# A change to a kernel

A Trainium2 kernel in Tile for eight cores. Each change is traced through the code before it is run; then its result is given, and at the end why.

## The inputs

From the reference program:

~~~python
kernel_name = 'mk_conv_preact_d4_conv_nchw2048_r4_1588b6'
~~~

The reference program's inputs, by name, type and shape, before any split over the cores:

~~~text
x: bfloat16 [4, 512, 16, 32]
L0_conv_gate_w: bfloat16 [8, 512]
L0_conv_w1: bfloat16 [8, 1024, 512]
L0_conv_w2: bfloat16 [8, 512, 1024]
L0_conv_w3: bfloat16 [8, 1024, 512]
L1_conv_w3: bfloat16 [512, 1, 3]
L1_conv_w7: bfloat16 [512, 1, 7]
L1_conv_w15: bfloat16 [512, 1, 15]
L1_conv_w_mix: bfloat16 [32, 96]
L2_conv_w3: bfloat16 [512, 1, 3]
L2_conv_w7: bfloat16 [512, 1, 7]
L2_conv_w15: bfloat16 [512, 1, 15]
L2_conv_w_mix: bfloat16 [32, 96]
L3_conv_w3: bfloat16 [512, 1, 3]
L3_conv_w7: bfloat16 [512, 1, 7]
L3_conv_w15: bfloat16 [512, 1, 15]
L3_conv_w_mix: bfloat16 [32, 96]
~~~

## The kernel

This version passes the check below.

~~~python
import contextlib
import numpy as np
import concourse.bass as bass
from concourse import mybir
from concourse.libnrt import PhysicalAddress, get_dma_mask_from_physical, logical_to_physical_core_id
BF = mybir.dt.bfloat16
F32 = mybir.dt.float32
I32 = mybir.dt.int32
U32 = mybir.dt.uint32
ALU = mybir.AluOpType
ACT = mybir.ActivationFunctionType
AX = mybir.AxisListType
GROUPS = [list(range(8))]
NT = 2048
D = 512
F = 1024
W = 96
TL = 32
CAP = 640
LEAD = 128
HP = LEAD + CAP
TAPS = (3, 7, 15)
JB = (2, 3, 5)
JU = (6, 10, 18)
J4 = (8, 12, 20)
NN = 76
NH = 12
NTOK = 304
NWARM = 4
NW1 = 4
def input_shard_spec():
    return {}
def _consts():
    p = np.arange(128)
    cb = np.zeros((128, 512), np.float32)
    cb[:, 0:128] = np.eye(128)
    cb[:, 128:256] = (p[:, None] > p[None, :])
    cb[:, 256:384] = 1.0
    cb[:, 384:512] = p[None, :]
    cf = np.zeros((128, 193), np.float32)
    cf[80:, 136] = 1.0
    cf[:, 0:128] = (p[:, None] // 16 == p[None, :] // 16) / 16.0
    cf[:, 128:136] = np.arange(8)[None]
    cf[:, 137:193] = -(np.arange(8)[None, :] > np.arange(7)[:, None]).astype(np.float32).reshape(1, 56)
    return cb, cf
def kernel(tc, ins, outs, dbg=None):
    nc = tc.nc
    V, S, PE, GP, SY = nc.vector, nc.scalar, nc.tensor, nc.gpsimd, nc.sync
    xin = ins["x"][:, :, :, :].rearrange("b t h d -> (b t) (h d)")
    cbn, cfn = _consts()
    import ml_dtypes
    btab = nc.inline_tensor(cbn.astype(ml_dtypes.bfloat16), name="btab")
    ftab = nc.inline_tensor(cfn, name="ftab")
    import ml_dtypes
    hm = np.zeros((8, 128, NN), np.float32)
    hm[0::2, :, 0:NH] = 1e28
    htab = nc.inline_tensor(hm.reshape(8, 128 * NN).astype(ml_dtypes.bfloat16), name="htab")
    with contextlib.ExitStack() as es:
        cp = es.enter_context(tc.sbuf_pool(name="cp", bufs=1))
        wk = es.enter_context(tc.sbuf_pool(name="wk", bufs=2))
        ps = es.enter_context(tc.psum_pool(name="ps", bufs=2))
        pid_s = SY.partition_id()
        pid_v = V.partition_id()
        ET = mybir.EngineType
        es.enter_context(tc.manual_schedule(engines={ET.PE, ET.Activation, ET.DVE, ET.Pool, ET.SP}))
        def evac(eng, out, in_):
            (S.copy if eng == "S" else V.tensor_copy)(out=out, in_=in_)
        x_own = cp.tile([128, 3, D], BF, name="x_own")
        SY.dma_start(x_own[:, 1:3, :], xin[bass.ds(pid_s * 256, 256), :].rearrange("(b p) d -> p b d", p=128))
        perm = cp.tile([128, 128], BF, name="perm")
        cb = cp.tile([128, 512], BF, name="cb")
        S.dma_start(cb[:], btab[:, :])
        cf = cp.tile([128, 193], F32, name="cf")
        S.dma_start(cf[:], ftab[:, :])
        gate = cp.tile([8, D], BF, name="gate")
        SY.dma_start(gate[:], ins["L0_conv_gate_w"][:, :])
        ident, tri, ones, iot = (cb[:, 128 * i:128 * i + 128] for i in range(4))
        gsum = cf[:, 0:128]
        iota8 = cf[:, 128:136]
        junk = cp.tile([128, 512], BF, name="junk")
        V.memset(junk[:], 0.0)
        xc = [cp.tile([128, HP], BF, name=f"xc{c}", tag=("Sel", "xd", "sq", "T12")[c]) for c in range(4)]
        for c in range(4):
            V.memset(xc[c][:].bitcast(F32), 0.0)
        mhalf = cp.tile([128, 4], F32, name="mhalf")
        V.memset(mhalf[:], -0.5)
        mine = cp.tile([128, 8], F32, name="mine")
        V.memset(mine[:], 0.0)
        V.memset(mine[:, bass.ds(pid_v, 1)], 1.0)
        onesn = cp.tile([128, 128], BF, name="onesn")
        GP.memset(onesn[:], 1.0 / 8192.0)
        epst = cp.tile([128, 1], F32, name="epst")
        GP.memset(epst[:], 1e-5)
        actw = wk.tile([128, 1], F32, name="actw")
        S.activation(out=actw[:], in_=mhalf[:, 0:1], func=ACT.Silu)
        w1r = cp.tile([128, 8, D], BF, name="w1r", tag="rawA")
        w32r = cp.tile([128, 2, 4096], BF, name="w32r", tag="rawBC")
        w3r = w32r[:, 0].rearrange("p (b d) -> p b d", b=8)
        w2r = w32r[:, 1].rearrange("p (b f) -> p b f", b=4)
        for w_, nm in ((w1r[:], "L0_conv_w1"), (w3r, "L0_conv_w3")):
            for h in range(2):
                SY.dma_start(w_[:, 4 * h:4 * h + 4, :], ins[nm][bass.ds(pid_s, 1), 512 * h:512 * h + 512, :].rearrange("o (b p) d -> p (o b) d", p=128))
        SY.dma_start(x_own[:, 0, :], xin[bass.ds((pid_s * 256 + (NT - 128)) % NT, 128), :])
        wmix = cp.tile([32, 3, 96], BF, name="wmix")
        traw = cp.tile([128, 3, 100], BF, name="traw")
        ROFF = (0, 12, 40)
        SOFF = (0, 24, 64)
        for l in range(3):
            SY.dma_start(wmix[:, l, :], ins[f"L{l+1}_conv_w_mix"][:, :])
            for s, k in enumerate(TAPS):
                SY.dma_start(traw[:, l, ROFF[s]:ROFF[s] + 4 * k].rearrange("p (h k) -> p h k", k=k), ins[f"L{l+1}_conv_w{k}"][:, :, :].rearrange("(h p) o k -> p h (o k)", p=128))
        def late_loads():
            SY.dma_start(hold[:], xs[1][0:1, 1, 7, :])
            SY.dma_start(w2r, ins["L0_conv_w2"][bass.ds(pid_s, 1), :, :].rearrange("o (b p) f -> p (o b) f", p=128))
            SY.dma_start(hbig[:], htab[bass.ds(pid_s, 1), :].rearrange("o (p f) -> (o p) f", p=128))
        hold = cp.tile([1, W], BF, name="hold")
        hbig = cp.tile([128, NN], BF, name="hbig")
        xs = [cp.tile([128, 2, 8, W], BF, name=f"xs{z}", tag=f"xs{z}") for z in range(2)]
        xr = [cp.tile([128, 2, 8, W], BF, name=f"xr{z}", tag=f"xr{z}") for z in range(2)]
        cnts = cp.tile([128, 8], BF, name="cnts")
        cnta = cp.tile([128, 8, 8], BF, name="cnta")
        ccx = tc.collective(replica_groups=GROUPS, shared_outs=[xr[0][:], xr[1][:], cnta[:]], sems=5)
        cc = ccx.__enter__()
        RP = cp.tile([128, 4, 3, 136], BF, name="RP")
        GP.memset(RP[:], 0.0)
        Ts = {}
        TAGS = {(1, 0): "w3T", (1, 1): "w2T", (2, 0): "xs0", (2, 1): "w1T", (2, 2): "rawBC"}
        def t_alloc(l, s, eng=GP):
            T = Ts[l, s] = cp.tile([128, 16, J4[s], 32], BF, name=f"T{l}{s}", tag=TAGS.get((l, s), f"T{l}{s}"))
            eng.memset(T[:, :, 0:2, :], 0.0)
        def warm(n, w=512):
            wup = ps.tile([128, 512], F32, name="wup", tag="Y")
            for _ in range(n):
                PE.matmul(wup[:, 0:w], lhsT=junk[:, 0:128], rhs=junk[:, 0:w], start=True, stop=True)
        for a in range(4):
            V.tensor_copy(out=perm[:, 32 * a:32 * a + 32], in_=cb[:, 32 * (3 - a):32 * (3 - a) + 32])
        warm(8)
        t_alloc(0, 2)
        gT = cp.tile([128, 4, 8], BF, name="gT")
        sg = cp.tile([128, 8], F32, name="sg")
        mrn = cp.tile([128, 3, 3], F32, name="mrn")
        Mk = cp.tile([128, 3, 8], BF, name="Mk")
        Wg = cp.tile([128, 3, 8], F32, name="Wg")
        def gating(bs, first):
            n = len(bs)
            sl_ = slice(bs[0], bs[0] + n)
            def t(name, shape, dt=F32):
                return wk.tile([128, n] + shape, dt, name=f"{name}{n}", bufs=1)
            xtp = ps.tile([128, 8, 128], BF, name="xtp", tag="Y")
            for i, b in enumerate(bs):
                for c in range(4):
                    PE.transpose(xtp[:, i * 4 + c, :], x_own[:, b, 128 * c:128 * c + 128], ident)
            xT = wk.tile([128, 8, 128], BF, name="xT", bufs=1)
            me = t("me", [2])
            if first:
                gtp = ps.tile([128, 4, 8], BF, name="gtp", tag="sm")
                for c in range(4):
                    PE.transpose(gtp[:, c, :], gate[:, 128 * c:128 * c + 128], ident[0:8, 0:8])
                scr = wk.tile([128, D], BF, name="scr", bufs=1)
                S.activation(out=scr[:], in_=x_own[:, 2, :], func=ACT.Copy, scale=1.0 / D, accum_out=me[:, 1, 0:1])
                S.activation(out=scr[:], in_=x_own[:, 2, :], func=ACT.Square, scale=D ** -0.5, accum_out=me[:, 1, 1:2])
            for i in range(n):
                S.copy(out=xT[:, 4 * i:4 * i + 4, :], in_=xtp[:, 4 * i:4 * i + 4, :])
            st6 = t("st6", [6])
            mv = t("mv", [2])
            V.bn_stats(out=st6[:, 0, :], in_=x_own[:, bs[0], :])
            V.bn_aggr(out=mv[:, 0, :], in_=st6[:, 0, :])
            V.tensor_copy(out=me[:, 0:1, 0], in_=mv[:, 0:1, 0])
            V.tensor_tensor(out=me[:, 0:1, 1], in0=mv[:, 0:1, 0], in1=mv[:, 0:1, 0], op=ALU.mult)
            V.tensor_tensor(out=me[:, 0:1, 1], in0=me[:, 0:1, 1], in1=mv[:, 0:1, 1], op=ALU.add)
            if first:
                V.tensor_copy(out=gT[:], in_=gtp[:])
            yield
            gps = ps.tile([128, 2 * n], F32, name="gps", tag="sm")
            PE.matmul(gps[:], lhsT=gsum, rhs=me[:].rearrange("p b k -> p (b k)"), start=True, stop=True)
            gm = t("gm", [2])
            V.tensor_copy(out=gm[:].rearrange("p b k -> p (b k)"), in_=gps[:])
            var = t("var", [])
            V.tensor_tensor(out=var[:], in0=gm[:, :, 0], in1=gm[:, :, 0], op=ALU.mult)
            V.tensor_scalar(out=mrn[:, sl_, 0], in0=gm[:, :, 0], scalar1=-1.0, scalar2=None, op0=ALU.mult)
            V.scalar_tensor_tensor(out=var[:], in0=gm[:, :, 1], scalar=1e-5, in1=var[:], op0=ALU.add, op1=ALU.subtract)
            GP.tensor_tensor(out=mrn[:, sl_, 1], in0=var[:], in1=mhalf[:, 0:n], op=ALU.pow)
            if not first:
                yield
            else:
                GP.tensor_tensor(out=mrn[:, sl_, 2], in0=mrn[:, sl_, 0], in1=mrn[:, sl_, 1], op=ALU.mult)
                sgp = ps.tile([128, 8], F32, name="sgp", tag="sm")
                for c in range(4):
                    PE.matmul(sgp[:], lhsT=ones, rhs=gT[:, c, :], start=(c == 0), stop=(c == 3))
                V.tensor_copy(out=sg[:], in_=sgp[:])
                wpiece(w1r, w1T, 0, 0, "S")
            lg = ps.tile([128, 3, 8], F32, name="lg", tag="sm")
            for i in range(n):
                for c in range(4):
                    PE.matmul(lg[:, i, :], lhsT=xT[:, i * 4 + c, :], rhs=gT[:, c, :], start=(c == 0), stop=(c == 3))
            m8 = t("m8", [8])
            ix = t("ix", [8], U32)
            lc = t("lc", [8])
            for i, b in enumerate(bs):
                V.scalar_tensor_tensor(out=lc[:, i, :], in0=sg[:], scalar=mrn[:, b, 0:1], in1=lg[:, i, :], op0=ALU.mult, op1=ALU.add)
            for i, b in enumerate(bs):
                V.max(out=m8[:, i, :], in_=lc[:, i, :])
            for i, b in enumerate(bs):
                V.max_index(out=ix[:, i, :], in_max=m8[:, i, :], in_values=lc[:, i, :])
            yield
            tk = t("tk", [2, 8])
            V.tensor_tensor(out=tk[:], in0=iota8.unsqueeze(1).unsqueeze(1).broadcast_to([128, n, 2, 8]), in1=ix[:, :, 0:2].unsqueeze(3).broadcast_to([128, n, 2, 8]), op=ALU.is_equal)
            V.tensor_tensor(out=Mk[:, sl_, :], in0=tk[:, :, 0, :], in1=tk[:, :, 1, :], op=ALU.add)
            yield
            if not first:
                V.tensor_tensor(out=mrn[:, sl_, 2], in0=mrn[:, sl_, 0], in1=mrn[:, sl_, 1], op=ALU.mult)
            yield
            dd = t("dd", [])
            V.tensor_tensor(out=dd[:], in0=m8[:, :, 0], in1=m8[:, :, 1], op=ALU.subtract)
            V.tensor_tensor(out=dd[:], in0=dd[:], in1=mrn[:, sl_, 1], op=ALU.mult)
            yield
            th = t("th", [])
            S.activation(out=th[:], in_=dd[:], func=ACT.Tanh, scale=0.5)
            yield
            gw = t("gw", [2])
            for k in range(2):
                V.tensor_scalar(out=gw[:, :, k], in0=th[:], scalar1=0.5 - k, scalar2=0.5, op0=ALU.mult, op1=ALU.add)
            V.tensor_tensor(out=tk[:], in0=tk[:], in1=gw[:].unsqueeze(3).broadcast_to([128, n, 2, 8]), op=ALU.mult)
            V.tensor_tensor(out=Wg[:, sl_, :], in0=tk[:, :, 0, :], in1=tk[:, :, 1, :], op=ALU.add)
            yield
        w1T = cp.tile([128, 4, F], BF, name="w1T", tag="w1T")
        w3T = cp.tile([128, 4, F], BF, name="w3T", tag="w3T")
        w2T = cp.tile([128, 8, D], BF, name="w2T", tag="w2T")
        def wpiece(wr, wT, h, c2, eng):
            tp = ps.tile([128, 2, 512], BF, name="tpw", tag="A", bufs=4)
            for c in range(2):
                for j in range(4):
                    PE.transpose(tp[:, c, 128 * j:128 * j + 128], wr[:, 4 * h + j, 128 * (2 * c2 + c):128 * (2 * c2 + c) + 128], ident)
            if eng is None:
                return tp
            evac(eng, wT[:, 2 * c2:2 * c2 + 2, 512 * h:512 * h + 512], tp[:])
        def w2piece(i, eng):
            tp = ps.tile([128, 1024], BF, name="tpw2", tag="Y")
            for f in range(2):
                for db in range(4):
                    PE.transpose(tp[:, 512 * f + 128 * db:512 * f + 128 * db + 128], w2r[:, db, 128 * (2 * i + f):128 * (2 * i + f) + 128], ident)
            evac(eng, w2T[:, 2 * i:2 * i + 2, :].rearrange("p f d -> p (f d)"), tp[:])
        G0 = gating([1, 2], True)
        next(G0)
        next(G0)
        xn0 = cp.tile([128, 2, D], BF, name="xn0")
        for b in range(2):
            GP.tensor_scalar(out=xn0[:, b, :], in0=x_own[:, 1 + b, :], scalar1=mrn[:, 1 + b, 1:2], scalar2=mrn[:, 1 + b, 2:3], op0=ALU.mult, op1=ALU.add)
        wpiece(w1r, w1T, 0, 1, "S")
        wpiece(w1r, w1T, 1, 0, "S")
        next(G0)
        SC = ps.tile([128, 3, 8], F32, name="SC", tag="sm")
        PE.matmul(SC[:, 1:3, :], lhsT=tri, rhs=Mk[:, 1:3, :], start=True, stop=False, skip_group_check=True)
        PE.matmul(SC[:, 1, :], lhsT=ones, rhs=Mk[:, 2, :], start=False, stop=True, skip_group_check=True)
        cntp = ps.tile([128, 8], F32, name="cntp", tag="sm")
        for b in (1, 2):
            PE.matmul(cntp[:], lhsT=ones, rhs=Mk[:, b, :], start=(b == 1), stop=(b == 2))
        cnt0 = cp.tile([128, 8], F32, name="cnt0")
        S.activation(out=cnt0[:], in_=cntp[:], func=ACT.Copy, bias=0.5)
        wpiece(w1r, w1T, 1, 1, "S")
        sla = wk.tile([128, 2, 8], F32, name="sla", bufs=1)
        V.tensor_scalar(out=sla[:], in0=Mk[:, 1:3, :], scalar1=1000.0, scalar2=float(W - 1 - 1000), op0=ALU.mult, op1=ALU.add)
        next(G0)
        sl2 = wk.tile([128, 16, 2], BF, name="sl2", bufs=1)
        V.tensor_tensor(out=sl2[:], in0=sla[:].rearrange("p b e -> p (b e)").unsqueeze(2).broadcast_to([128, 16, 2]), in1=SC[:, 1:3, :].rearrange("p b e -> p (b e)").unsqueeze(2).broadcast_to([128, 16, 2]), op=ALU.subtract)
        P = cp.tile([128, 2, 8, W], BF, name="P", tag="P")
        for b in range(2):
            V.tensor_tensor(out=P[:, b].rearrange("p e (x y) -> p e x y", y=2),
                            in0=iot[:, 0:W].rearrange("p (x y) -> p x y", y=2).unsqueeze(1).broadcast_to([128, 8, W // 2, 2]),
                            in1=sl2[:, 8 * b:8 * b + 8, :].unsqueeze(2).broadcast_to([128, 8, W // 2, 2]), op=ALU.is_equal)
        V.tensor_scalar(out=cnts[:], in0=cnt0[:], scalar1=float(1 << 24), scalar2=float(1 << 24), op0=ALU.add, op1=ALU.subtract)
        inc_c = cc.remote_dma_broadcast_einops(cnta[:], cnts[:], remote_sem=cc.sems[4], repeat="R p f -> S p R f")
        if True:
            incs = []
            for c in range(4):
                z, ci = c // 2, c % 2
                dps = [ps.tile([128, 4 * W], F32, name="dp", **(dict(tag="A", bufs=4) if ci else dict(tag="Y"))) for _ in range(2)]
                for b in range(2):
                    for eh in range(2):
                        PE.matmul(dps[eh][:], lhsT=xn0[:, b, 128 * c:128 * c + 128], rhs=P[:, b, 4 * eh:4 * eh + 4, :].rearrange("p e w -> p (e w)"), start=(b == 0), stop=(b == 1))
                for eh in range(2):
                    evac("SV"[eh], xs[z][:, ci, 4 * eh:4 * eh + 4, :], dps[eh][:].rearrange("p (e w) -> p e w", w=W))
                incs.append(cc.remote_dma_broadcast_einops(xr[z][:, ci], xs[z][:, ci], remote_sem=cc.sems[c], rearrange="R P S F -> S P R F"))
            cc.wait_inc(cc.sems[4], inc_c, acquire=[cnta[:]])
            for c in range(4):
                cc.wait_inc(cc.sems[c], incs[c], acquire=[xr[c // 2][:, c % 2]])
        ccx.__exit__(None, None, None)
        sfx = wk.tile([128, 7, 8], F32, name="sfx", bufs=1)
        V.scalar_tensor_tensor(out=sfx[:], in0=cnta[:, :, bass.ds(pid_v, 1)].rearrange("p s o -> p o s").broadcast_to([128, 7, 8]), scalar=float(W),
                               in1=cf[:, 137:193].rearrange("p (d s) -> p d s", d=7), op0=ALU.min, op1=ALU.mult)
        sfr = wk.tile([128, 7], F32, name="sfr", bufs=1)
        V.tensor_reduce(out=sfr[:], in_=sfx[:], axis=AX.X, op=ALU.add)
        qi = cp.tile([128, 7], I32, name="qi")
        V.tensor_scalar(out=qi[:], in0=sfr[:], scalar1=float(HP - 128), scalar2=0.0, op0=ALU.add, op1=ALU.max)
        late_loads()
        for b in range(4):
            for s, K in enumerate(TAPS):
                GP.tensor_copy(out=RP[:, b, :, SOFF[s]:SOFF[s] + 4 * JU[s]].rearrange("p l (h u) -> p l h u", u=JU[s])[:, :, :, b:b + K],
                               in_=traw[:, :, ROFF[s]:ROFF[s] + 4 * K].rearrange("p l (h k) -> p l h k", k=K))
        for h in range(2):
            for c2 in range(2):
                tpl = wpiece(w3r, w3T, h, c2, "SVSS"[2 * h + c2])
        _, qv = nc.values_load_multi_w_load_instructions(qi[0:1, :], engines=(ET.DVE, ET.PE), min_val=0, max_val=HP - 128, skip_runtime_bounds_check_because="qi is clamped at 0 and is HP - 128 less a sum of counts")
        def close_up(c, d):
            V.tensor_copy(out=xc[c][:, 32:HP][:, bass.ds(qv[d], W)] if d < 7 else xc[c][:, HP - W:HP], in_=xr[c // 2][:, c % 2, d, :])
        steps = [[(0, r), (1, r)] for r in range(4)] + [[(0, r), (1, r), (2, r - 4)] for r in range(4, 8)] + [[(2, r), (3, r - 4)] for r in range(4, 8)] + [[(3, r)] for r in range(4, 8)]
        for i, row in enumerate(steps):
            for c, r in row:
                close_up(c, 7 - r)
        wsel = cp.tile([128, 4, 408, 2], BF, name="wsel")
        def taps(h4):
            tp = ps.tile([128, 512], F32, name="tapp", tag="Y")
            for b in range(4):
                PE.matmul(tp[32 * b:32 * b + 32, 0:408], lhsT=ident[:, 32 * h4:32 * h4 + 32], rhs=RP[:, b].rearrange("p l n -> p (l n)"), start=True, stop=True, skip_group_check=True)
            S.copy(out=wsel[:, h4], in_=tp[:, 0:408].unsqueeze(2).broadcast_to([128, 408, 2]))
        wmT = cp.tile([128, 3, 3, 32], BF, name="wmT")
        mp = ps.tile([128, 9, 32], F32, name="mp", tag="sm")
        for i in range(9):
            for b in range(4):
                PE.matmul(mp[32 * b:32 * b + 32, i, :], lhsT=wmix[:, i // 3, 32 * (i % 3):32 * (i % 3) + 32], rhs=ident[0:32, 0:32], start=(i == 0), stop=(i == 8), skip_group_check=True)
        S.copy(out=wmT[:].rearrange("p l i c -> p (l i) c"), in_=mp[:])
        warm(NW1)
        G1 = gating([0], False)
        next(G1)
        rel = cp.tile([128, 3, 8], F32, name="rel")
        late = cp.tile([128, 3, 8], BF, name="late")
        lred = cp.tile([128, 1], F32, name="lred")
        full = cp.tile([128, 1], I32, name="full")
        yr2 = cp.tile([128, 4096], BF, name="yr2", tag="rawA")
        ys2 = cp.tile([128, 4096], BF, name="ys2", tag="w1T")
        YC = ((0, 256), (256, 128), (384, 128))
        ZC = ((0, 0), (0, 1), (1, 0), (2, 0))
        yr, ys = ([t_[:, 8 * c0:8 * (c0 + cw)].rearrange("p (e c) -> p e c", e=8) for c0, cw in YC] for t_ in (yr2, ys2))
        Sel = cp.tile([128, 8, 4, NN], BF, name="Sel", tag="Sel")
        sTb = {1: cp.tile([128, 8, 128], BF, name="sT1", tag="P"), 2: cp.tile([128, 8, 128], BF, name="sT2", tag="xs1"), 0: cp.tile([128, 8, 128], BF, name="sT0")}
        def sel_build(b, e4):
            for e in range(e4 * 4, e4 * 4 + 4):
                V.tensor_scalar(out=sTb[b][:, e, :], in0=iot, scalar1=rel[:, b, e:e + 1], scalar2=Wg[:, b, e:e + 1], op0=ALU.is_equal, op1=ALU.mult)
        def sel_piece(b, e4, eng):
            tp = ps.tile([128, 4, 128], BF, name="tp", tag="A", bufs=4)
            for k in range(4):
                PE.transpose(tp[:, k, :], sTb[b][:, e4 * 4 + k, :], ident)
            n0, n1, t0 = (0, NH, 80) if b == 0 else (NH + 32 * (b - 1), NH + 32 * b, 0)
            evac(eng, Sel[:, e4 * 4:e4 * 4 + 4, :, n0:n1], tp[:, :, t0:].rearrange("p e (n a) -> p e a n", a=4))
        t_alloc(0, 1)
        t_alloc(0, 0)
        cch = tc.collective(replica_groups=GROUPS, shared_outs=[yr2[:]], sems=3)
        ccy = cch.__enter__()
        def t_chunks(l, eng, s, hs=range(16)):
            if (l, s) not in Ts:
                t_alloc(l, s, eng)
            T = Ts[l, s]
            for h in hs:
                r = (16 * s + h) % 3
                o0 = l * 136 + SOFF[s] + (h // 4) * JU[s]
                eng.tensor_tensor(out=T[:, h, 2:, :].rearrange("p u (x y) -> p u x y", y=2),
                                  in0=wsel[:, h % 4, o0:o0 + JU[s], :].unsqueeze(2).broadcast_to([128, JU[s], 16, 2]),
                                  in1=wmT[:, l, r, :].rearrange("p (x y) -> p x y", y=2).unsqueeze(1).broadcast_to([128, JU[s], 16, 2]), op=ALU.mult)
                yield 0.05 + 0.0176 * JU[s]
        def all_chunks(lst):
            for l, s in lst:
                yield from t_chunks(l, V, s)
        chunks = all_chunks([(0, 2), (0, 1), (0, 0), (1, 2)])
        def fill(us):
            while us > 0:
                c = next(chunks, None)
                if c is None:
                    return
                us -= c
        hT = cp.tile([128, 8, HP], BF, name="hT", tag="hT")
        HC = CAP // 2
        SB = [(1, 0), (1, 1), (2, 0), (2, 1), (0, 0), (0, 1)]
        def extra(i):
            if i == 2:
                next(G1)
                for k in (2, 3):
                    list(t_chunks(2, GP, 0, range(k, 16, 4)))
            if i == 3:
                next(G1)
            if i == 4:
                next(G1)
                next(G1)
                V.tensor_scalar(out=Mk[:, 0, :], in0=Mk[:, 0, :], scalar1=cf[:, 136:137], scalar2=None, op0=ALU.mult)
                next(G0)
                next(G1)
            if i == 5:
                next(G0)
                next(G1)
            if i == 6:
                PE.matmul(SC[:, 0, :], lhsT=tri, rhs=Mk[:, 0, :], start=True, stop=True, skip_group_check=True)
                V.tensor_scalar(out=rel[:], in0=SC[:], scalar1=-1.0, scalar2=float(TL + W - 1), op0=ALU.mult, op1=ALU.add)
                V.tensor_tensor(out=rel[:, 0, :], in0=rel[:, 0, :], in1=cnts[:], op=ALU.subtract)
                next(G0)
            if i == 7:
                next(G1)
                V.tensor_scalar(out=late[:, 0, :], in0=rel[:, 0, :], scalar1=0.0, scalar2=None, op0=ALU.is_lt)
                V.tensor_scalar(out=late[:, 1:3, :], in0=rel[:, 1:3, :], scalar1=float(TL), scalar2=None, op0=ALU.is_lt)
                V.tensor_tensor(out=late[:], in0=late[:], in1=Mk[:], op=ALU.mult)
            if i == 14:
                lsum = ps.tile([128, 24], F32, name="lsum", tag="sm")
                PE.matmul(lsum[:], lhsT=ones, rhs=late[:].rearrange("p b e -> p (b e)"), start=True, stop=True)
                tot = wk.tile([128, 8], F32, name="tot", bufs=1)
                V.tensor_reduce(out=tot[:], in_=cnta[:].rearrange("p s e -> p e s"), axis=AX.X, op=ALU.add)
                lall = wk.tile([128, 32], F32, name="lall", bufs=1)
                V.tensor_scalar(out=lall[:, 24:32], in0=tot[:], scalar1=float(CAP), scalar2=None, op0=ALU.is_gt)
                V.tensor_copy(out=lall[:, 0:24], in_=lsum[:])
                V.tensor_reduce(out=lred[:], in_=lall[:], axis=AX.X, op=ALU.add)
                V.tensor_copy(out=full[:], in_=lred[:])
            if i < 2:
                taps(i + 2)
            if 4 <= i < 8:
                w2piece(i - 4, "S")
            if 8 <= i < 14:
                sel_build(*SB[i - 8])
            if i == 4:
                list(t_chunks(2, GP, 2))
            if 2 <= i < 8:
                fill(0.5)
        def up(pp, f, hh, c, i):
            PE.matmul(pp[i][:], lhsT=(w1T, w3T)[i][:, c, 128 * f:128 * f + 128], rhs=xc[c][:, LEAD + HC * hh:LEAD + HC * hh + HC], start=(c == 0), stop=(c == 3))
        ahead = [[ps.tile([128, HC], F32, name=f"pp{i}", tag="A", bufs=4) for i in range(2)] for _ in range(2)]
        for c in range(4):
            for hh in range(2):
                for i in range(2):
                    up(ahead[hh], 0, hh, c, i)
            if c < 2:
                taps(c)
                list(t_chunks(2, GP, 0, range(c, 16, 4)))
        for f in range(8):
            for hh in range(2):
                pp = ahead[hh] if f == 0 else [ps.tile([128, HC], F32, name=f"pp{i}", tag="A", bufs=4) for i in range(2)]
                if f:
                    for i in range(2):
                        for c in range(4):
                            up(pp, f, hh, c, i)
                sl = wk.tile([128, HC], BF, name="sl", bufs=3)
                S.activation(out=sl[:], in_=pp[0][:], func=ACT.Silu)
                V.tensor_tensor(out=hT[:, f, LEAD + hh * HC:LEAD + hh * HC + HC], in0=sl[:], in1=pp[1][:], op=ALU.mult)
                extra(2 * f + hh)
        if True:
            cc = ccy
            incs = []
            yT = [cp.tile([128, 2, HP], BF, name=f"yT{i}", tag=f"xr{i}") for i in range(2)]
            for i in range(2):
                V.memset(yT[i][:, :, 0:LEAD], 0.0)
            def to_slots(c, engs):
                z, ci = ZC[c]
                n = 8 // len(engs)
                for i, eng in enumerate(engs):
                    tp = ps.tile([128, n, 128], BF, name="tpy", tag="Y")
                    for d in range(n * i, n * i + n):
                        PE.transpose(tp[:, d - n * i, :], yT[c // 2][:, c % 2, bass.ds(qv[d], 128) if d < 7 else slice(HP - 128, HP)], ident)
                    evac(eng, ys[z][:, n * i:n * i + n, 128 * ci:128 * ci + 128], tp[:])
            def yexchange(z):
                incs.append(cc.remote_dma_broadcast_einops(yr[z], ys[z], remote_sem=cc.sems[z], rearrange="R P S F -> S P R F"))
            for c in range(4):
                for hh in range(2):
                    yp = ps.tile([128, HC], F32, name="yp", tag="A", bufs=4)
                    for f in range(8):
                        PE.matmul(yp[:], lhsT=w2T[:, f, 128 * c:128 * c + 128], rhs=hT[:, f, LEAD + HC * hh:LEAD + HC * hh + HC], start=(f == 0), stop=(f == 7))
                    evac("S", yT[c // 2][:, c % 2, LEAD + HC * hh:LEAD + HC * hh + HC], yp[:])
                    if hh == 0 and c:
                        to_slots(c - 1, "SV")
                        if c == 1:
                            t_alloc(1, 2, V)
                        if c == 2:
                            t10 = t_chunks(1, GP, 0)
                        if c > 1:
                            yexchange(c - 2)
                            for _ in range(4):
                                next(t10)
                    if c == 2 and hh == 0:
                        over = nc.values_load(full[0:1, 0:1], engines=(ET.PE, ET.Activation, ET.DVE, ET.SP, ET.Pool), min_val=0, max_val=1 << 20)
                    if 2 * c + hh < 6:
                        sel_piece(*SB[2 * c + hh], "S")
                    fill(1.3 if c < 2 else 1.0 if hh == 0 and c == 2 else 0.6)
        identp = ident.rearrange("p (n a) -> p a n", a=4)
        cpts = [ps.tile([128, NTOK], F32, name="cpt", tag="A", bufs=4) for _ in range(4)]
        def own_rows(c):
            cp3 = cpts[c][:].rearrange("p (a n) -> p a n", a=4)
            cc_ = slice(128 * c, 128 * c + 128)
            PE.matmul(cp3[:, :, 0:NH], lhsT=x_own[:, 0, cc_], rhs=identp[:, :, 20:32], start=True, stop=False, skip_group_check=True)
            for b in range(2):
                PE.matmul(cp3[:, :, NH + 32 * b:NH + 32 * b + 32], lhsT=x_own[:, 1 + b, cc_], rhs=identp, start=False, stop=False, skip_group_check=True)
        def expert_rows(c):
            z, ci = ZC[c]
            for e in range(8):
                PE.matmul(cpts[c][:], lhsT=yr[z][:, e, 128 * ci:128 * ci + 128], rhs=Sel[:, e].rearrange("p a n -> p (a n)"), start=False, stop=(e == 7), skip_group_check=True)
        xd = cp.tile([128, 4, 384], BF, name="xd", tag="xd")
        acc = cp.tile([128, 3, D], F32, name="acc", tag="w2T")
        fb = cp.tile([128, 12, 512], BF, name="fb", tag="hT")
        wge = cp.tile([128, 3, 1], F32, name="wge")
        with tc.If(over != 0, preferred_fallthrough_block=False):
            for b in range(3):
                V.tensor_scalar(out=fb[:, 0, :], in0=x_own[:, b, :], scalar1=mrn[:, b, 1:2], scalar2=mrn[:, b, 2:3], op0=ALU.mult, op1=ALU.add)
                tp = ps.tile([128, 4, 128], BF, name="tpd", tag="Y")
                for c in range(4):
                    PE.transpose(tp[:, c, :], fb[:, 0, 128 * c:128 * c + 128], ident)
                S.copy(out=xd[:, :, 128 * b:128 * b + 128], in_=tp[:])
                V.tensor_copy(out=acc[:, b, :], in_=x_own[:, b, :])
            with tc.For_i(0, 8, 1) as e:
                V.tensor_copy(out=wge[:], in_=Wg[:, :, bass.ds(e, 1)])
                with tc.For_i(0, F, 128) as f:
                    raw = fb[:, 0:3, :]
                    wt = fb[:, 6:9, :]
                    SY.dma_start(raw[:, 0, :], ins["L0_conv_w1"][bass.ds(e, 1), bass.ds(f, 128), :].rearrange("o f d -> (o f) d"))
                    SY.dma_start(raw[:, 1, :], ins["L0_conv_w3"][bass.ds(e, 1), bass.ds(f, 128), :].rearrange("o f d -> (o f) d"))
                    SY.dma_start(raw[:, 2, :].rearrange("p (b f) -> p b f", b=4), ins["L0_conv_w2"][bass.ds(e, 1), :, bass.ds(f, 128)].rearrange("o (b p) f -> p (o b) f", p=128))
                    for k in range(3):
                        tp = ps.tile([128, 4, 128], BF, name="tpd", tag="Y")
                        for c in range(4):
                            PE.transpose(tp[:, c, :], raw[:, k, 128 * c:128 * c + 128], ident)
                        evac("SVS"[k], wt[:, k, :], tp[:].rearrange("p c f -> p (c f)"))
                    pp = [ps.tile([128, 384], F32, name=f"ppd{k}", tag="sm") for k in range(2)]
                    for k in range(2):
                        for c in range(4):
                            PE.matmul(pp[k][:], lhsT=wt[:, k, 128 * c:128 * c + 128], rhs=xd[:, c, :], start=(c == 0), stop=(c == 3))
                    S.activation(out=fb[:, 9, 0:384], in_=pp[0][:], func=ACT.Silu)
                    V.tensor_tensor(out=fb[:, 10, 0:384], in0=fb[:, 9, 0:384], in1=pp[1][:], op=ALU.mult)
                    for b in range(3):
                        yb = ps.tile([128, 512], F32, name="yb", tag="Y")
                        PE.matmul(yb[:], lhsT=fb[:, 10, 128 * b:128 * b + 128], rhs=wt[:, 2, :], start=True, stop=True)
                        V.scalar_tensor_tensor(out=acc[:, b, :], in0=yb[:], scalar=wge[:, b, :], in1=acc[:, b, :], op0=ALU.mult, op1=ALU.add)
            for b in range(3):
                V.tensor_copy(out=x_own[:, b, :], in_=acc[:, b, :])
            V.memset(Sel[:], 0.0)
        to_slots(3, "SV")
        yexchange(2)
        for c in range(4):
            own_rows(c)
        for z in range(3):
            cc.wait_inc(cc.sems[z], incs[z], acquire=[yr[z]])
        cch.__exit__(None, None, None)
        expert_rows(0)
        expert_rows(1)
        fill(1.0)
        list(t10)
        t11 = t_chunks(1, GP, 1, range(12))
        t11v = t_chunks(1, V, 1, range(12, 16))
        for _ in range(2):
            next(t11)
        S.activation(out=actw[:], in_=epst[:], func=ACT.Sqrt)
        cv5 = cp.tile([128, 4, 16, NN], BF, name="cv5", tag="hT")
        xb = cp.tile([128, 16, NN], BF, name="xb0", tag="P")
        sq = cp.tile([128, 16, NN], BF, name="sq", tag="sq")[:]
        def stat_tiles():
            return [ps.tile([128, NN], F32, name=f"stp{k}", tag=("sm", "Y")[k]) for k in range(2)]
        stp = stat_tiles()
        def square(xb, h0, h1, n0):
            S.activation(out=sq[:, h0:h1, n0:], in_=xb[:, h0:h1, n0:], func=ACT.Square)
        def stats(stp, xb, heads, n0, first, last):
            for k, src in ((0, xb), (1, sq)):
                for i, h in enumerate(heads):
                    PE.matmul(stp[k][:, n0:], lhsT=onesn[:], rhs=src[:, h, n0:], start=(first and k == 0 and i == 0), stop=(last and i == len(heads) - 1), skip_group_check=True)
        def halo_stats(stp, n0):
            PE.matmul(stp[1][:, n0:NN], lhsT=ones, rhs=hbig[:, n0:], start=True, stop=False, skip_group_check=True)
        xnat = cp.tile([128, 4, 4, NN], BF, name="xnat", tag="xr1")
        sqn = sq.rearrange("p (c a) n -> p c a n", a=4)
        def relayout(c, pieces, c0=None):
            c0 = c if c0 is None else c0
            for i in pieces:
                q, hh = 3 - i // 4, i % 4
                (GP.tensor_copy if c == 3 and i > 11 else S.copy if (c == 2 and i > 11) or (c == 3 and i < 10) else V.tensor_copy)(out=xb[32 * q:32 * q + 32, 4 * c0 + hh:4 * c + 4:4, :], in_=xnat[32 * hh:32 * hh + 32, c0:c + 1, 3 - q, :])
        def nstats(c):
            for k, src in ((0, xnat), (1, sqn)):
                for a in range(4):
                    PE.matmul(stp[k][:], lhsT=onesn[:], rhs=src[:, c, a, :], start=(k == 0 and c == 0 and a == 0), stop=(c == 3 and a == 3), skip_group_check=True)
        halo_stats(stp, 0)
        for c in range(4):
            if c > 1:
                expert_rows(c)
            evac("VVSS"[c], xnat[:, c].rearrange("p a n -> p (a n)"), cpts[c][:])
            S.activation(out=sqn[:, c].rearrange("p a n -> p (a n)"), in_=cpts[c][:], func=ACT.Square)
            if c == 1:
                relayout(1, range(16), 0)
            if c == 2:
                relayout(2, range(16))
            if c > 1:
                nstats(c - 2)
        nstats(2)
        nstats(3)
        relayout(3, (10, 11, 12, 13, 14, 15, 0, 1, 2, 3))
        list(t11)
        if dbg is not None:
            SY.dma_start(dbg["x1"][:, :], xb[:].rearrange("p h n -> p (h n)"))
        def warm2():
            wt = ps.tile([128, 512], F32, name="wt", tag="Y")
            for _ in range(NWARM):
                PE.matmul(wt[:], lhsT=ident, rhs=cb[:], start=True, stop=True)
        warm2()
        for l in range(3):
            n0 = 4 * l
            nw = NN - n0
            ng = 19 - l
            red = wk.tile([128, 2, 19], F32, name="red")
            for k in range(2):
                V.tensor_reduce(out=red[:, k, l:], in_=stp[k][:, n0:].rearrange("p (g f) -> p g f", f=4), axis=AX.X, op=ALU.add)
            m2 = wk.tile([128, 19], F32, name="m2")
            S.activation(out=m2[:, l:], in_=red[:, 0, l:], func=ACT.Square)
            vv = wk.tile([128, 19], F32, name="vv")
            V.scalar_tensor_tensor(out=vv[:, l:], in0=red[:, 1, l:], scalar=1e-5, in1=m2[:, l:], op0=ALU.add, op1=ALU.subtract)
            rn = wk.tile([128, 19], F32, name="rn")
            re = wk.tile([128, 2, 19, 4], BF, name="re")
            S.copy(out=re[:, 1, l:, :], in_=red[:, 0, l:].unsqueeze(2).broadcast_to([128, ng, 4]))
            V.reciprocal(out=rn[:, l:], in_=vv[:, l:])
            if l == 0:
                relayout(3, range(4, 7))
            S.activation(out=re[:, 0, l:, :], in_=rn[:, l:].unsqueeze(2).broadcast_to([128, ng, 4]), func=ACT.Sqrt)
            if l == 0:
                relayout(3, range(7, 10))
            ref = re[:].rearrange("p k g f -> p k (g f)")
            xn = cv5[:, 2 + l % 2]
            def center(g):
                hs = slice(4 * g, 4 * g + 4)
                V.tensor_tensor(out=xn[:, hs, n0:], in0=xb[:, hs, n0:], in1=ref[:, 1, n0:].unsqueeze(1).broadcast_to([128, 4, nw]), op=ALU.subtract)
            def scale(g):
                hs = slice(4 * g, 4 * g + 4)
                V.tensor_tensor(out=xn[:, hs, n0:], in0=xn[:, hs, n0:], in1=ref[:, 0, n0:].unsqueeze(1).broadcast_to([128, 4, nw]), op=ALU.mult)
            GO = ((0, 1, 2, 3), (1, 2, 3, 0), (3, 0, 1, 2))[l]
            center(GO[0])
            scale(GO[0])
            center(GO[1])
            center(GO[2])
            scale(GO[1])
            scale(GO[2])
            center(GO[3])
            scale(GO[3])
            n1 = n0 + 4
            if l < 2:
                xb2 = cv5[:, l]
                stp = stat_tiles()
                halo_stats(stp, n1)
            else:
                xb2 = cp.tile([128, 16, NN], BF, name="xb3", tag="xr0")[:]
                of = outs[0][:, :, :, :].rearrange("b t h d -> (b t) (h d)").rearrange("(s n a) c -> n s a c", s=8, a=4)
                PIECE = ((0, 0, 64), (8, 0, 64))
                fo = [cp.tile([w, 4, 8, 32], BF, name=f"fo{i}", tag=("Sel", "xs1", "xr1")[i]) for i, (h, c, w) in enumerate(PIECE)]
                fin = [cp.tile([PIECE[i][2], 8, 1024], BF, name=f"fin{i}", tag=tag) for i, tag in enumerate(("T01", "w3T"))]
                cco = es.enter_context(tc.collective(replica_groups=GROUPS, shared_outs=[t_[:] for t_ in fin], sems=2))
                def to_tokens(i, h0, nh, c0, w, eng, tag):
                    tp = ps.tile([w, 4, 128], F32, name="tpo", tag=tag)
                    for k in range(nh):
                        PE.matmul(tp[:, k, :], lhsT=xb2[:, h0 + k, NH + c0:NH + c0 + w], rhs=perm[:], start=(k == 0), stop=(k == nh - 1), skip_group_check=True)
                    evac(eng, fo[i][:, :, h0 % 8:h0 % 8 + nh, :], tp[:, 0:nh].rearrange("p h (a d) -> p a h d", a=4))
                def send(i):
                    for arm in tc.SwitchCoreId([ET.Pool], n=256):
                        me = arm.logical % 8
                        phys = [logical_to_physical_core_id(arm.logical - me + r, arm.node_id_4) for r in range(8)]
                        masks = [get_dma_mask_from_physical(p, phys[0]) for p in phys]
                        to = PhysicalAddress.from_phys(phys[0], node_id=arm.node_id_4)
                        if me:
                            cco.remote_dma(fin[i][:, me, :], fo[i][:].rearrange("p a h d -> p (a h d)"), remote_sem=cco.sems[i], pid=to.pnc, routing_id=to.rid, dma_engine_mask=masks[me])
                        else:
                            cco.wait_entry_barrier(synchronizes=[fin[i][:, 1:, :]])
                            cco.wait_inc(cco.sems[i], sum(bin(m).count("1") for m in masks[1:]), acquire=[fin[i][:, 1:, :]])
            def conv(cv, h0, nh, c0, w, res, mid):
                first = True
                for hh in range(nh):
                    if hh == nh // 2:
                        mid()
                    h = h0 + hh
                    o = cv[:, hh, c0:c0 + w]
                    if res:
                        PE.matmul(o, lhsT=ident, rhs=xb[:, h, c0:c0 + w], start=first, stop=False, skip_group_check=True)
                        first = False
                    for i3 in range(3):
                        i_ = 3 * h + i3
                        s, hs = i_ // 16, i_ % 16
                        J = JB[s]
                        Th = Ts[l, s][:, hs, :, :].rearrange("p u d -> p (u d)")
                        for j in range(J):
                            jj = J - 1 - j
                            rhs = xn[:, hs, c0 - j:c0 + w - j]
                            PE.matmul(o, lhsT=Th[:, 128 * jj:128 * jj + 128], rhs=rhs, start=first, stop=(hh == nh - 1 and i3 == 2 and jj == 0), skip_group_check=True)
                            first = False
            def add(cv, h0, nh, c0, w):
                V.tensor_tensor(out=xb2[:, h0:h0 + nh, c0:c0 + w], in0=cv[:, :, c0:c0 + w], in1=xb[:, h0:h0 + nh, c0:c0 + w], op=ALU.add)
            if l == 2:
                SEG = ((0, 4, 4, 0, 64), (0, 0, 4, 0, 64), (1, 12, 4, 0, 64), (1, 8, 2, 0, 64), (1, 10, 2, 0, 64))
                def mid_of(k):
                    def mid():
                        if 1 <= k < 3:
                            to_tokens(*SEG[k - 1], "S", ("Y", "sm")[k % 2])
                            if k == 2:
                                send(0)
                        if k == 4:
                            to_tokens(*SEG[2], "S", "sm")
                    return mid
                for k, (i, h0, nh, c0, w) in enumerate(SEG):
                    cv = ps.tile([128, nh, NN], F32, name="cv", tag="A", bufs=4)
                    conv(cv, h0, nh, NH + c0, w, False, mid_of(k))
                    add(cv, h0, nh, NH + c0, w)
                to_tokens(*SEG[3], "V", "Y")
                to_tokens(*SEG[4], "S", "sm")
                send(1)
                break
            HG = ((12, 4), (8, 4), (4, 4), (2, 2), (0, 2)) if l else ((0, 4), (4, 4), (8, 4), (12, 2), (14, 2))
            pe_res = ((4,), (3, 4))[l]
            for g, (h0, nh) in enumerate(HG):
                cv = ps.tile([128, nh, NN], F32, name="cv", tag="A", bufs=4)
                conv(cv, h0, nh, n1, NN - n1, g in pe_res, lambda: None)
                if g in pe_res:
                    S.copy(out=xb2[:, h0:h0 + nh, n1:], in_=cv[:, :, n1:])
                    S.activation(out=sq[:, h0:h0 + nh, n1:], in_=cv[:, :, n1:], func=ACT.Square)
                else:
                    add(cv, h0, nh, n1, NN - n1)
                    if l == 0:
                        fill(0.9)
                        next(t11v)
                    square(xb2, h0, h0 + nh, n1)
                if True:
                    for gps_ in {1: ((0,),), 2: ((1,),), 4: ((2, 3), (4,))}.get(g, ()):
                        stats(stp, xb2, [h for gp in gps_ for h in range(HG[gp][0], sum(HG[gp]))], n1, gps_ == (0,), gps_ == (4,))
            if l == 0:
                fill(99)
                list(t_chunks(2, GP, 1))
            warm2()
            xb = xb2
        def own(eng, i):
            h, c, w = PIECE[i]
            eng.dma_start(of[c:c + w, 0, :, 32 * h:32 * h + 256], fo[i][:].rearrange("p a h d -> p a (h d)"))
        def others(eng, i, a):
            h, c, w = PIECE[i]
            eng.dma_start(of[c:c + w, 1:, a, 32 * h:32 * h + 256], fin[i][:, 1:, 256 * a:256 * a + 256])
        for i in range(2):
            with tc.If(pid_s == 0):
                own(SY, i)
                for a in range(4):
                    others(SY, i, a)
~~~

## The check

Each version is built for the chip and then run in the instruction-level simulator with its race detector on. The run must end, and the outputs must be finite and agree with the reference within bounds. A version can fail by a data race, a semaphore race, a deadlock, NaN or inf, wrong values, a read of memory that it has not written, or a refusal by the build. The simulator fills memory that was never written with NaN and refuses most reads of bytes that still belong to an earlier tile. Tile gives a tile its slot at its first write; tiles of one tag take their slots in the order in which the code first writes them, while other ready work may be reordered; a deadlock over slots is found when the kernel is built.

## Change 1, to the kernel above

~~~diff
--- before.py
+++ after.py
@@ -476,58 +476,20 @@
                     fill(1.3 if c < 2 else 1.0 if hh == 0 and c == 2 else 0.6)
         identp = ident.rearrange("p (n a) -> p a n", a=4)
         cpts = [ps.tile([128, NTOK], F32, name="cpt", tag="A", bufs=4) for _ in range(4)]
-        def own_rows(c):
+        def own_rows(c, last=False):
             cp3 = cpts[c][:].rearrange("p (a n) -> p a n", a=4)
             cc_ = slice(128 * c, 128 * c + 128)
             PE.matmul(cp3[:, :, 0:NH], lhsT=x_own[:, 0, cc_], rhs=identp[:, :, 20:32], start=True, stop=False, skip_group_check=True)
             for b in range(2):
-                PE.matmul(cp3[:, :, NH + 32 * b:NH + 32 * b + 32], lhsT=x_own[:, 1 + b, cc_], rhs=identp, start=False, stop=False, skip_group_check=True)
+                PE.matmul(cp3[:, :, NH + 32 * b:NH + 32 * b + 32], lhsT=x_own[:, 1 + b, cc_], rhs=identp, start=False, stop=last and b == 1, skip_group_check=True)
         def expert_rows(c):
             z, ci = ZC[c]
             for e in range(8):
                 PE.matmul(cpts[c][:], lhsT=yr[z][:, e, 128 * ci:128 * ci + 128], rhs=Sel[:, e].rearrange("p a n -> p (a n)"), start=False, stop=(e == 7), skip_group_check=True)
-        xd = cp.tile([128, 4, 384], BF, name="xd", tag="xd")
-        acc = cp.tile([128, 3, D], F32, name="acc", tag="w2T")
-        fb = cp.tile([128, 12, 512], BF, name="fb", tag="hT")
-        wge = cp.tile([128, 3, 1], F32, name="wge")
-        with tc.If(over != 0, preferred_fallthrough_block=False):
-            for b in range(3):
-                V.tensor_scalar(out=fb[:, 0, :], in0=x_own[:, b, :], scalar1=mrn[:, b, 1:2], scalar2=mrn[:, b, 2:3], op0=ALU.mult, op1=ALU.add)
-                tp = ps.tile([128, 4, 128], BF, name="tpd", tag="Y")
-                for c in range(4):
-                    PE.transpose(tp[:, c, :], fb[:, 0, 128 * c:128 * c + 128], ident)
-                S.copy(out=xd[:, :, 128 * b:128 * b + 128], in_=tp[:])
-                V.tensor_copy(out=acc[:, b, :], in_=x_own[:, b, :])
-            with tc.For_i(0, 8, 1) as e:
-                V.tensor_copy(out=wge[:], in_=Wg[:, :, bass.ds(e, 1)])
-                with tc.For_i(0, F, 128) as f:
-                    raw = fb[:, 0:3, :]
-                    wt = fb[:, 6:9, :]
-                    SY.dma_start(raw[:, 0, :], ins["L0_conv_w1"][bass.ds(e, 1), bass.ds(f, 128), :].rearrange("o f d -> (o f) d"))
-                    SY.dma_start(raw[:, 1, :], ins["L0_conv_w3"][bass.ds(e, 1), bass.ds(f, 128), :].rearrange("o f d -> (o f) d"))
-                    SY.dma_start(raw[:, 2, :].rearrange("p (b f) -> p b f", b=4), ins["L0_conv_w2"][bass.ds(e, 1), :, bass.ds(f, 128)].rearrange("o (b p) f -> p (o b) f", p=128))
-                    for k in range(3):
-                        tp = ps.tile([128, 4, 128], BF, name="tpd", tag="Y")
-                        for c in range(4):
-                            PE.transpose(tp[:, c, :], raw[:, k, 128 * c:128 * c + 128], ident)
-                        evac("SVS"[k], wt[:, k, :], tp[:].rearrange("p c f -> p (c f)"))
-                    pp = [ps.tile([128, 384], F32, name=f"ppd{k}", tag="sm") for k in range(2)]
-                    for k in range(2):
-                        for c in range(4):
-                            PE.matmul(pp[k][:], lhsT=wt[:, k, 128 * c:128 * c + 128], rhs=xd[:, c, :], start=(c == 0), stop=(c == 3))
-                    S.activation(out=fb[:, 9, 0:384], in_=pp[0][:], func=ACT.Silu)
-                    V.tensor_tensor(out=fb[:, 10, 0:384], in0=fb[:, 9, 0:384], in1=pp[1][:], op=ALU.mult)
-                    for b in range(3):
-                        yb = ps.tile([128, 512], F32, name="yb", tag="Y")
-                        PE.matmul(yb[:], lhsT=fb[:, 10, 128 * b:128 * b + 128], rhs=wt[:, 2, :], start=True, stop=True)
-                        V.scalar_tensor_tensor(out=acc[:, b, :], in0=yb[:], scalar=wge[:, b, :], in1=acc[:, b, :], op0=ALU.mult, op1=ALU.add)
-            for b in range(3):
-                V.tensor_copy(out=x_own[:, b, :], in_=acc[:, b, :])
-            V.memset(Sel[:], 0.0)
+        for c in range(4):
+            own_rows(c)
         to_slots(3, "SV")
         yexchange(2)
-        for c in range(4):
-            own_rows(c)
         for z in range(3):
             cc.wait_inc(cc.sems[z], incs[z], acquire=[yr[z]])
         cch.__exit__(None, None, None)
@@ -540,7 +502,6 @@
         for _ in range(2):
             next(t11)
         S.activation(out=actw[:], in_=epst[:], func=ACT.Sqrt)
-        cv5 = cp.tile([128, 4, 16, NN], BF, name="cv5", tag="hT")
         xb = cp.tile([128, 16, NN], BF, name="xb0", tag="P")
         sq = cp.tile([128, 16, NN], BF, name="sq", tag="sq")[:]
         def stat_tiles():
@@ -565,12 +526,14 @@
             for k, src in ((0, xnat), (1, sqn)):
                 for a in range(4):
                     PE.matmul(stp[k][:], lhsT=onesn[:], rhs=src[:, c, a, :], start=(k == 0 and c == 0 and a == 0), stop=(c == 3 and a == 3), skip_group_check=True)
+        def to_channels(c):
+            evac("VVSS"[c], xnat[:, c].rearrange("p a n -> p (a n)"), cpts[c][:])
+            S.activation(out=sqn[:, c].rearrange("p a n -> p (a n)"), in_=cpts[c][:], func=ACT.Square)
         halo_stats(stp, 0)
         for c in range(4):
             if c > 1:
                 expert_rows(c)
-            evac("VVSS"[c], xnat[:, c].rearrange("p a n -> p (a n)"), cpts[c][:])
-            S.activation(out=sqn[:, c].rearrange("p a n -> p (a n)"), in_=cpts[c][:], func=ACT.Square)
+            to_channels(c)
             if c == 1:
                 relayout(1, range(16), 0)
             if c == 2:
@@ -578,6 +541,53 @@
             if c > 1:
                 nstats(c - 2)
         nstats(2)
+        xd = cp.tile([128, 4, 384], BF, name="xd", tag="xd")
+        acc = cp.tile([128, 3, D], F32, name="acc", tag="rawA")
+        fb = cp.tile([128, 12, 512], BF, name="fb", tag="hT")
+        wge = cp.tile([128, 3, 1], F32, name="wge")
+        with tc.If(over != 0, preferred_fallthrough_block=False):
+            for b in range(3):
+                V.tensor_scalar(out=fb[:, 0, :], in0=x_own[:, b, :], scalar1=mrn[:, b, 1:2], scalar2=mrn[:, b, 2:3], op0=ALU.mult, op1=ALU.add)
+                tp = ps.tile([128, 4, 128], BF, name="tpd", tag="Y")
+                for c in range(4):
+                    PE.transpose(tp[:, c, :], fb[:, 0, 128 * c:128 * c + 128], ident)
+                S.copy(out=xd[:, :, 128 * b:128 * b + 128], in_=tp[:])
+                V.tensor_copy(out=acc[:, b, :], in_=x_own[:, b, :])
+            with tc.For_i(0, 8, 1) as e:
+                V.tensor_copy(out=wge[:], in_=Wg[:, :, bass.ds(e, 1)])
+                with tc.For_i(0, F, 128) as f:
+                    raw = fb[:, 0:3, :]
+                    wt = fb[:, 6:9, :]
+                    SY.dma_start(raw[:, 0, :], ins["L0_conv_w1"][bass.ds(e, 1), bass.ds(f, 128), :].rearrange("o f d -> (o f) d"))
+                    SY.dma_start(raw[:, 1, :], ins["L0_conv_w3"][bass.ds(e, 1), bass.ds(f, 128), :].rearrange("o f d -> (o f) d"))
+                    SY.dma_start(raw[:, 2, :].rearrange("p (b f) -> p b f", b=4), ins["L0_conv_w2"][bass.ds(e, 1), :, bass.ds(f, 128)].rearrange("o (b p) f -> p (o b) f", p=128))
+                    for k in range(3):
+                        tp = ps.tile([128, 4, 128], BF, name="tpd", tag="Y")
+                        for c in range(4):
+                            PE.transpose(tp[:, c, :], raw[:, k, 128 * c:128 * c + 128], ident)
+                        evac("SVS"[k], wt[:, k, :], tp[:].rearrange("p c f -> p (c f)"))
+                    pp = [ps.tile([128, 384], F32, name=f"ppd{k}", tag="A", bufs=4) for k in range(2)]
+                    for k in range(2):
+                        for c in range(4):
+                            PE.matmul(pp[k][:], lhsT=wt[:, k, 128 * c:128 * c + 128], rhs=xd[:, c, :], start=(c == 0), stop=(c == 3))
+                    S.activation(out=fb[:, 9, 0:384], in_=pp[0][:], func=ACT.Silu)
+                    V.tensor_tensor(out=fb[:, 10, 0:384], in0=fb[:, 9, 0:384], in1=pp[1][:], op=ALU.mult)
+                    for b in range(3):
+                        yb = ps.tile([128, 512], F32, name="yb", tag="Y")
+                        PE.matmul(yb[:], lhsT=fb[:, 10, 128 * b:128 * b + 128], rhs=wt[:, 2, :], start=True, stop=True)
+                        V.scalar_tensor_tensor(out=acc[:, b, :], in0=yb[:], scalar=wge[:, b, :], in1=acc[:, b, :], op0=ALU.mult, op1=ALU.add)
+            for b in range(3):
+                V.tensor_copy(out=x_own[:, b, :], in_=acc[:, b, :])
+            halo_stats(stp, 0)
+            for c in range(4):
+                cpts[c] = ps.tile([128, NTOK], F32, name="cptd", tag="A", bufs=4)
+                own_rows(c, True)
+                to_channels(c)
+                if c < 3:
+                    nstats(c)
+            relayout(1, range(16), 0)
+            relayout(2, range(16))
+        cv5 = cp.tile([128, 4, 16, NN], BF, name="cv5", tag="hT")
         nstats(3)
         relayout(3, (10, 11, 12, 13, 14, 15, 0, 1, 2, 3))
         list(t11)
~~~

### Trace

1. Hunks, in order.
 - `own_rows` gains `last`, which sets only `stop` on the b==1 matmul.
 - The `over` block leaves its old place, and `V.memset(Sel[:], 0.0)` leaves with it. `own_rows` now runs before `to_slots(3)` and `yexchange(2)` (tag A, four banks).
 - The `cv5` declaration (tag hT) moves below the block.
 - `to_channels` wraps the evacuation and Square.
 - After `nstats(2)` the block returns. `acc` moves from tag w2T to rawA, and `ppd` from tag sm to A. At its end come `halo_stats`, four `cptd` tiles, `own_rows(c, True)`, `to_channels`, `nstats(0..2)` and two relayouts. `nstats(3)` stays outside.

2. Tag A at `own_rows(0)`. The four `cpt` tiles need all four slots. Earlier users are `yp` (last at c=3, hh=1) and the `sel_piece` tiles (last at 2c+hh=5). Each is evacuated by `evac("S", ...)`, issued before `own_rows`. Could PE wait on something behind itself? S needs only matmuls already issued for those tiles, so slots come free. `to_slots(3)` follows and reads yT1, also written by those evacuations. No cycle.

3. Waits that went with the old block. `own_rows` reads `x_own`, loaded at the start. `yexchange(2)` reads `ys[2]`, filled by `to_slots(3)`, which still precedes it. The three `wait_inc` calls still precede `expert_rows(0)`. `qv` and `over` are loaded earlier, so the register values are available at both places.

4. Tag w2T. `TAGS` gives (1,1) the tag w2T. `next(t11)` twice now writes T11 before the block, and `list(t11)` continues after it. An `acc` left on w2T would have been first written after T11 while T11 was still live. The line `name="acc", tag="rawA"` removes that conflict.

5. Tag rawA: w1r, yr2, acc. w1r is 8·512·2 = 8192 B, yr2 is 8192 B, and acc is 3·512·4 = 6144 B, so the slot does not grow. Could `acc` overwrite `yr2` while it is read, or while a peer still writes it? All peers' pieces are awaited for z = 0, 1, 2. The readers are `expert_rows(0..3)`: 0 and 1 come after the exit, 2 and 3 in the c loop. All stand before the block, so acc's first write depends on their release. No later line reads `yr`.

6. Tags hT and xd. On hT the order is hT, fb, cv5. `cv5` is first written in the layer loop through `xn` and `xb2`, after the block, and its declaration also comes later. hT's readers are the `yp` matmuls, long issued. xd takes xc1's slot, whose readers are the `up` matmuls. P holds xb0, xr1 holds xnat and sq holds sq: each is first written before the block and belongs to no tile inside it.

7. PSUM at the block: tag sm. `stp[0]` holds one of two slots. Two `ppd` tiles live together would need two more, which would never be free. The diff puts them on A with `bufs=4`. Are A's slots free? All four `cpts` have been read by `evac` and Square, c=3 included, and the list entries are replaced before further use. Each `ppd` pair is consumed by Silu and by the multiply.

8. Tag Y. `stp[1]`, started by `halo_stats`, holds one slot through the block. `tpd` and `yb` share the other. Per trip: three `tpd` tiles, each evacuated before the next needs the slot, then three `yb`, each drained by `scalar_tensor_tensor`. Does allocation need strict alternation? Passing code answers: SC holds an sm slot from its first matmul to extra(6) while cntp, mp, gps and lg pass in sequence through the other, which alternation could not serve. One free slot therefore suffices, and PE never waits on its own later instruction: `yb` b=1 waits on V's read of `yb` b=0.

9. Branch not taken. `stp[1]` starts in `halo_stats`; `stp[0]` starts in `nstats(0)` with `start=(k == 0 and c == 0 and a == 0)`. Then come nstats 1 and 2 and, after the block, 3, with stop at c==3. These are the same operands and accumulation as before. `own_rows` has start on the first matmul only; the others write disjoint columns whose bits that start cleared, as the Trainium skill's PSUM page describes, and `expert_rows` adds. Values are unchanged.

10. Branch taken, first part. `acc` copies x_own, loops 8 × 8 chunks, and writes back x_own. WAR: the earlier `own_rows` reads x_own on PE, and the V write back to it is a tracked dependency. `halo_stats(stp, 0)` again clears stp[1]'s bank; `nstats(0)` clears stp[0]'s. Old sums are thus discarded.

11. Branch taken, second part. For c = 0..3 a fresh `cptd` (304·4 = 1216 B, one bank) gets `own_rows`, whose three matmuls cover NH, 32 and 32 columns of each a, all 76. Without expert rows this equals the former result, where Sel was zeroed. `to_channels` rewrites xnat and sqn for c, and `nstats` runs for 0, 1, 2. `nstats(3)` then reads the new c=3.

12. xb after the taken branch. `relayout(1, range(16), 0)` covers c 0 and 1, `relayout(2, ...)` covers c 2, and c 3 comes entirely after the block: indices 10–15 and 0–3, then 4–6 and 7–9 in layer 0. All 16 pieces use the new xnat.

13. Operands. Inside the block ACT and DVE evacuate PSUM, and GP touches none of it, since GP relayout applies only to c==3. Silu inside follows the Sqrt preload; Sqrt is used again later. The Trainium skill's ScalarE page says the compiler back end puts a load before every activation that needs one, so this closes.

14. Later names: `stp`, `xnat`, `sqn`, `relayout` and `to_channels` are all defined before the block. `cpts[c] =` changes the list that the closures read. fin tiles, cco semaphores and output DMAs are untouched.

15. Weighing: the riskiest new access is `acc` over `yr2`'s bytes, closed by the waits on all three z and by `expert_rows(2)` and `(3)` standing before the block. Next is slot pressure on Y and A, closed by the evacuations in steps 7 and 8. What remains is how the builder carries slot releases into a conditional, which the printed lines show only by the same pattern. A pass is expected.

Verdict before the run: it passes the check (chance of passing: 83 in 100).

### Result

The version deadlocked.

~~~text
concourse.bass_interp.DeadlockException: Deadlock detected!
Tile tpd_1383 (needed by I-1355, BassTileLoopBlock from kernel.py::556) is waiting for a slot of tag 'Y' of pool 'ps' (bufs=2); only 1 of that tag's slots is held (by stp1_1243), but this control-flow block can't start until as many are free as its body uses.
If the tiles on a line above must be live at the same time, raise bufs= for their tag or give some of them another tag.
Core 0, ins I-1422, InstTensorCopy from kernel.py::580 deadlocked waiting for instruction I-1415, InstTensorScalarPtr from kernel.py::578 to complete in instruction I-1422
Core 0, ins I-1422, InstTensorCopy from kernel.py::580 deadlocked waiting for instruction I-1355, BassTileLoopBlock from kernel.py::556 to start in instruction I-1422
Core 0, ins I-1423, InstTensorCopy from kernel.py::580 deadlocked waiting for instruction I-1418, InstTensorScalarPtr from kernel.py::578 to complete in instruction I-1423
Core 0, ins I-1423, InstTensorCopy from kernel.py::580 deadlocked waiting for instruction I-1422, InstTensorCopy from kernel.py::580 to start in instruction I-1423
Core 0, ins I-1424, InstTensorCopy from kernel.py::580 deadlocked waiting for instruction I-1423, InstTensorCopy from kernel.py::580 to start in instruction I-1424
Core 0, ins I-1425, InstMatmult from kernel.py::517 deadlocked waiting for instruction I-1355, BassTileLoopBlock from kernel.py::556 to start in instruction I-1425
Core 0, ins I-1427, InstMatmult from kernel.py::482 deadlocked waiting for instruction I-1422, InstTensorCopy from kernel.py::580 to complete in instruction I-1427
Core 0, ins I-1427, InstMatmult from kernel.py::482 deadlocked waiting for instruction I-1425, InstMatmult from kernel.py::517 to start in instruction I-1427
Core 0, ins I-1427, InstMatmult from kernel.py::482 d
~~~

## Trying a fix

The message stops I-1355, the `For_i(0, 8, 1)` block at line 556, for tag Y: `tpd_1383` waits, `stp1_1243` holds one of two slots, and the block cannot start until as many are free as its body uses. Its body rotates three `tpd` and three `yb` tiles over Y, so it likely takes both slots. `halo_stats` gives `stp[1]` its slot before the block, and `nstats(3)` after it still writes that tile. The change's new place for the block set this off; step 8 reasoned about straight-line tiles. The lines at 580, 517 and 482 only follow; the last is cut. A repair can keep Y out of the block while `stp` lives. Tag sm is shared with `stp[0]`; A has four slots, freed with the `cpts`. The `tpd` before the loop is on Y too.

~~~diff
--- before.py
+++ after.py
@@ -549,5 +549,5 @@
             for b in range(3):
                 V.tensor_scalar(out=fb[:, 0, :], in0=x_own[:, b, :], scalar1=mrn[:, b, 1:2], scalar2=mrn[:, b, 2:3], op0=ALU.mult, op1=ALU.add)
-                tp = ps.tile([128, 4, 128], BF, name="tpd", tag="Y")
+                tp = ps.tile([128, 4, 128], BF, name="tpd", tag="A", bufs=4)
                 for c in range(4):
                     PE.transpose(tp[:, c, :], fb[:, 0, 128 * c:128 * c + 128], ident)
@@ -563,5 +563,5 @@
                     SY.dma_start(raw[:, 2, :].rearrange("p (b f) -> p b f", b=4), ins["L0_conv_w2"][bass.ds(e, 1), :, bass.ds(f, 128)].rearrange("o (b p) f -> p (o b) f", p=128))
                     for k in range(3):
-                        tp = ps.tile([128, 4, 128], BF, name="tpd", tag="Y")
+                        tp = ps.tile([128, 4, 128], BF, name="tpd", tag="A", bufs=4)
                         for c in range(4):
                             PE.transpose(tp[:, c, :], raw[:, k, 128 * c:128 * c + 128], ident)
@@ -574,5 +574,5 @@
                     V.tensor_tensor(out=fb[:, 10, 0:384], in0=fb[:, 9, 0:384], in1=pp[1][:], op=ALU.mult)
                     for b in range(3):
-                        yb = ps.tile([128, 512], F32, name="yb", tag="Y")
+                        yb = ps.tile([128, 512], F32, name="yb", tag="A", bufs=4)
                         PE.matmul(yb[:], lhsT=fb[:, 10, 128 * b:128 * b + 128], rhs=wt[:, 2, :], start=True, stop=True)
                         V.scalar_tensor_tensor(out=acc[:, b, :], in0=yb[:], scalar=wge[:, b, :], in1=acc[:, b, :], op0=ALU.mult, op1=ALU.add)
~~~

The block now allocates PSUM only on A, so neither `stp` tile withholds a slot from it. All four `cpts` are evacuated before it, and `tpd`, `ppd`, `yb` and `cptd` are each drained by S or V inside, with at most two needed together. Each fits one bank and the bank total stays eight. The remaining risk is a second fault hidden behind this one, such as rewriting `stp`, `xb` and `xnat` inside the conditional; the dependencies look ordered. Chance of passing: 85 in 100.

The patched version passed the check.

The run confirms that the patch cures the fault for the check, though the patched version was not run on a chip. It undoes no line of the move: `tpd`, `yb` and `ppd` now share the four slots of `A`, and `Y` gives up its part in the block. The hunk for the `tpd` in the `If` outside the loops was not run alone, so the need for it is not proven.

## Why change 1 failed

The deciding rule comes from the message: a control-flow block starts only when as many of a tag's slots are free as its body uses for tiles first written in it, however soon each would come free inside. Before the change, the block stood ahead of `stat_tiles()`, so no tile of `Y` was held across it. Here the copies back to `x_own` and the later matmuls wait for the block, and the release of `stp[1]` lies beyond them, which closes the cycle.

On a chip. The build stops while the instructions are being ordered, so no program exists and nothing reaches a chip.

The trace in hindsight. Step 8 found the right place: "`stp[1]`, started by `halo_stats`, holds one slot through the block." It then closed with "One free slot therefore suffices". Its evidence, SC beside cntp, mp, gps and lg, is straight-line code, where each tile can take a slot as it is released. The moved tiles stand inside `tc.If` and two `tc.For_i`, and that slots are handed out one by one there too was assumed without a check. Counting `Y` as 2 slots less 1, against a body that rotates over 2, would have shown the shortage. The diff gave a hint: `ppd` was moved off `sm`, where `stp[0]` holds a slot, and `tpd` and `yb` got no such move. Step 15 called the pressure on `Y` closed by the evacuations, but those free slots inside a body that never starts. It then named slots in a conditional as a residue and still forecast a pass.

To carry over. When a control-flow block, or a loop inside it, is moved past the first write of a tile that outlives it and that its body does not use, subtract that tile's slot from its tag's `bufs` and check that all the slots the body rotates over are still free before the block starts; where the body uses two, one free slot being reusable in sequence is not enough.
